# A change to a kernel

A Trainium2 kernel in raw Bass. Each change is traced through the code before it is run; then its result is given, and at the end why.

## The inputs

From the reference program:

~~~python
kernel_name = 'mk_gnn_preln_d4_gnn_r8_113cc4'
~~~

The reference program's inputs, by name, type and shape:

~~~text
x: float32 [12500, 64]
src: int32 [400000]
dst: int32 [400000]
edge_weight: float32 [400000]
L0_gnn_W1: float32 [128, 64]
L0_gnn_b1: float32 [64]
L0_gnn_W2: float32 [64, 64]
L0_gnn_b2: float32 [64]
L1_gnn_W: float32 [64, 64]
L1_gnn_b: float32 [64]
L2_gnn_W1: float32 [128, 64]
L2_gnn_b1: float32 [64]
L2_gnn_W2: float32 [128, 64]
L2_gnn_b2: float32 [64]
L3_gnn_W_self: float32 [64, 64]
L3_gnn_b_self: float32 [64]
L3_gnn_W_neigh: float32 [64, 64]
L3_gnn_b_neigh: float32 [64]
~~~

## The kernel

This version passes the check below. Parts that the changes do not touch are left out, as marked.

~~~python
import concourse.bass as bass
from concourse import mybir
from contextlib import ExitStack
N, E, D = 12500, 400000, 64
P = 128
TILES = -(-N // P)
ROWS = P * TILES
LANE = E // P
K = 25
R = 5
BLOCKS = LANE // K
# ... lines 12 to 18 stand in the diff
BEYOND = 2.0 * E
def build(nc, x, src, dst, edge_weight, l0_w1, l0_b1, l0_w2, l0_b2, l1_w, l1_b,
          l2_w1, l2_b1, l2_w2, l2_b2, l3_ws, l3_bs, l3_wn, l3_bn, out):
    f32, bf16, i32 = mybir.dt.float32, mybir.dt.bfloat16, mybir.dt.int32
    ALU, ACT, AX = mybir.AluOpType, mybir.ActivationFunctionType, mybir.AxisListType
    assert N <= ROWS and E == P * LANE and LANE == K * R * ITERS and BLOCKS == R * ITERS
    ctx = ExitStack()
    with ctx:
        def sb(name, shape, dt=f32):
            return ctx.enter_context(nc.sbuf_tensor(name, shape, dt))
# ... lines 29 to 31 left out
        def sem(name):
            if name not in sems:
                sems[name] = ctx.enter_context(nc.semaphore(name))
            return sems[name]
        def dram(name, shape, dt=f32):
            return nc.dram_tensor(name, shape, dt).ap()
        tab_edge_a = dram("tab_edge_a", (ROWS, D))
        tab_edge_b = dram("tab_edge_b", (ROWS, D))
# ... lines 40 to 42 left out
        tab_last = dram("tab_last", (ROWS, D))
        edge_rows = dram("edge_rows", (E, D))
        first_rows = dram("first_rows", (E, D))
        accs = [dram(f"acc{k}", (ROWS + P, D)) for k in range(ACC_SETS * ACC_PER_SET)]
        X = sb("X", [P, TILES, D])
        HM = sb("HM", [P, TILES, 2 * D])
        H, M = HM[:, :, 0:D], HM[:, :, D:2 * D]
        dst_f = sb("dst_f", [P, LANE])
        limit = dst_f
        keep = sb("keep", [P, LANE])
        ring = sb("ring", [P, R, K, D])
        fill = sb("fill", [P, R, K, D])
# ... lines 55 to 61 left out
        dup2 = sb("dup2", [P, K])
        dupjunk = sb("dupjunk", [P, 2, 4, P], bf16)
        hT = sb("hT", [P, 2, 512])
# ... lines 65 to 72 stand in the diff
        iota_i = sb("iota_i", [P, P], i32)
        iota_b = sb("iota_b", [P, P], bf16)
        colp_i = sb("colp_i", [P, 2], i32)
        lane0 = sb("lane0", [P, 1])
        spare = sb("spare", [P, 1])
        ones = sb("ones", [P, TILES])
        w_ab = sb("w_ab", [D, 2 * D])
        w_diag = sb("w_diag", [P, P])
# ... lines 81 to 86 stand in the diff
        stat = {n: sb("stat_" + n, [P, TILES]) for n in
                ("mean", "var", "rstd", "deg", "has", "incl", "nsrc", "ndst", "inv", "tmp")}
        eps = sb("eps", [P, 1])
        start_i = sb("start_i", [P, TILES], i32)
        end_i = sb("end_i", [P, TILES], i32)
        fix_i = sb("fix_i", [P, 1], i32)
        first_i = sb("first_i", [P, 1], i32)
        prev_i = sb("prev_i", [P, 1], i32)
        col = {n: sb("col_" + n, [P, 1]) for n in
               ("first", "prev", "cnt", "cont", "whole", "k", "contL", "offs", "tot")}
        krow = sb("krow", [D, P])
# ... lines 98 to 102 left out
        tp = [ps(f"tp{k}", [P, 512]) for k in range(2)]
        om = [ps(f"om{k}", [P, 512]) for k in range(2)]
        hist = ps("hist", [P, TILES])
# ... lines 106 to 109 left out
        nrows = lambda a: a.rearrange("(p t) f -> p t f", p=P)
# ... lines 111 to 113 left out
        def wait(e, name, n):
            if not (isinstance(n, int) and n <= 0):
                e.wait_ge(sem(name), n)
        def gate(e):
            e.sem_inc(sem("gate_" + e.engine.name), 1)
# ... lines 119 to 122 left out
        class Chain:
# ... lines 124 to 129 left out
            def clear(self):
                self.e.sem_clear(sem(self.name))
                self.n = 0
        def bcast(ap2, n=D):
# ... lines 134 to 189 stand in the diff
            chain(e.tensor_scalar(ti, val, 1.0 / TILES, None, ALU.mult))
            chain(e.tensor_copy(q, ti))
            chain(e.scalar_tensor_tensor(out=r, in0=q, scalar=-float(TILES), in1=val, op0=ALU.mult, op1=ALU.add))
            chain(e.tensor_scalar(t, r, 0.0, None, ALU.is_lt))
            chain(e.tensor_tensor(q, q, t, ALU.subtract))
            chain(e.scalar_tensor_tensor(out=r, in0=t, scalar=float(TILES), in1=r, op0=ALU.mult, op1=ALU.add))
            chain(e.tensor_scalar(t, r, float(TILES), None, ALU.is_ge))
            chain(e.tensor_tensor(q, q, t, ALU.add))
            chain(e.scalar_tensor_tensor(out=r, in0=t, scalar=-float(TILES), in1=r, op0=ALU.mult, op1=ALU.add))
        def onehots(e, name, base, groups):
            for g in range(groups):
                k = g % HBUF
                wait(e, name + "_used", base + g - HBUF + 1)
                for c in range(HG):
                    j = g * HG + c
                    e.tensor_scalar(oh_q[:, k, c, :], iota_b[:, :], hq[:, j:j + 1], None, ALU.is_equal)
                    last = e.tensor_scalar(oh_r[:, k, c, :], iota_b[:, 0:TILES], hr[:, j:j + 1], None, ALU.is_equal)
                last.then_inc(sem(name + "_made"), 1)
        def count_tensor(e, name, base, groups, first):
            for g in range(groups):
                k = g % HBUF
                wait(e, name + "_made", base + g + 1)
                for c in range(HG):
                    last = e.matmul(hist[:, :], oh_q[:, k, c, :], oh_r[:, k, c, :],
# ... lines 214 to 221 stand in the diff
            wait(e, f"indexed{r}", i * 16 + (l * 16 * ITERS + 16))
            gate(e)
            for j in range(K):
                e.indirect_dma_start(out=ring[:, r, j, :], out_offset=None, in_=table[:, :],
                                     in_offset=bass.IndirectOffsetOnAxis(ap=idx[:, r, j:j + 1], axis=0))\
                    .then_inc(sem(f"gathered{l}_{r}"), 16)
        def pass_index(e, l, i, r):
            wait(e, f"gathered{l}_{r}", i * (16 * K))
            if l == 0:
                gate(e)
                wait(e, "scanned", i * R + (r - R + 1))
            gate(e)
            e.dma_start(idx[:, r, :], src_l[:, bass.ds((i * R + r) * K, K)]).then_inc(sem(f"indexed{r}"), 16)
# ... lines 235 to 240 left out
        def scan_columns(e, chain, buf, r, mask, op0, op1, cols, other=None):
# ... lines 242 to 246 left out
        def sum_pass_vector(e, l):
            chain = Chain(e, "v_loop")
            def body(i):
                for r in range(R):
                    load_masks(e, chain, i, r)
                    wait(e, f"gathered{l}_{r}", i * (16 * K) + 16 * K)
                    scan_columns(e, chain, ring, r, mblk[:, 0, :], ALU.mult, ALU.add, range(K))
                    chain.clear()
                    e.sem_inc(sem("scanned"), 1)
            loop(e, body)
        def fix_tensor(e, l):
            e.wait_ge(sem("tailed"), l + 1)
            e.transpose(pa[0:D, 0:P], tail[:, :], ident[:, :]).then_inc(sem("tail_turned"), 1)
            e.wait_ge(sem("carried"), l + 1)
            e.transpose(pb[:, 0:D], carryT[:, 0:P], ident[0:D, 0:D]).then_inc(sem("carry_turned"), 1)
        def fix_vector(e, chain, l, op0, op1, row, colc):
            e.tensor_copy(tail[:, :], ring[:, R - 1, K - 1, :]).then_inc(sem("tailed"), 1)
            chain(e.memset(M, 0.0))
            e.sem_inc(sem("cleared"), 1)
            e.wait_ge(sem("tail_turned"), l + 1)
            e.tensor_tensor_scan(out=carryT[:, 1:P + 1], data0=row[:, :], data1=pa[0:D, 0:P], initial=0.0,
                                 op0=op0, op1=op1).then_inc(sem("carried"), 1)
            e.wait_ge(sem("carry_turned"), l + 1)
            e.wait_ge(sem("fix_read"), 16 * (l + 1))
            e.scalar_tensor_tensor(out=fixrow[:, :], in0=pb[:, 0:D], scalar=colc[:, 0:1], in1=fixrow[:, :],
                                   op0=op0, op1=op1).then_inc(sem("fix_made"), 1)
        def fix_gpsimd(e, l):
            for r in range(R):
                e.wait_ge(sem(f"stored{r}"), 16 * ITERS * (l + 1))
            e.indirect_dma_start(out=fixrow[:, :], out_offset=None, in_=edge_rows[:, :],
                                 in_offset=bass.IndirectOffsetOnAxis(ap=fix_i[:, 0:1], axis=0))\
                .then_inc(sem("fix_read"), 16)
            e.wait_ge(sem("fix_made"), l + 1)
            e.indirect_dma_start(out=edge_rows[:, :], out_offset=bass.IndirectOffsetOnAxis(ap=fix_i[:, 0:1], axis=0),
                                 in_=fixrow[:, :], in_offset=None).then_inc(sem("fix_written"), 16)
            e.wait_ge(sem("fix_written"), 16 * (l + 1))
            e.wait_ge(sem("cleared"), l + 1)
            for t in range(TILES):
                e.indirect_dma_start(out=M[:, t, :], out_offset=None, in_=edge_rows[:, :],
                                     in_offset=bass.IndirectOffsetOnAxis(ap=end_i[:, t:t + 1], axis=0),
                                     bounds_check=E - 1, oob_is_err=False).then_inc(sem(f"node_rows{l}"), 16)
        def first_rows_gpsimd(e, k, table):
            for t in range(TILES):
                e.indirect_dma_start(out=first_rows[:, :],
                                     out_offset=bass.IndirectOffsetOnAxis(ap=start_i[:, t:t + 1], axis=0),
                                     in_=H[:, t, :], in_offset=None,
                                     bounds_check=E - 1, oob_is_err=False).then_inc(sem(f"placed{k}"), 16)
            e.indirect_dma_start(out=lane_init[:, :], out_offset=None, in_=table[:, :],
                                 in_offset=bass.IndirectOffsetOnAxis(ap=first_i[:, 0:1], axis=0))\
                .then_inc(sem(f"lane_read{k}"), 16)
        def lane_start_sync(e, k):
            e.wait_ge(sem(f"placed{k}"), 16 * TILES)
# ... lines 299 to 317 left out
        def wait_slot_added(e, i, r):
            if not (isinstance(i, int) and i == 0):
                for s in range(ACC_SETS):
# ... lines 321 to 332 stand in the diff
            e.dma_start(X[0:P - 1, :, :], x[0:(P - 1) * TILES, :].rearrange("(p t) f -> p t f", t=TILES))\
                .then_inc(sem("x_in"), 16)
            e.dma_start(X[P - 1:P, 0:LAST_ROWS, :], x[(P - 1) * TILES:N, :].rearrange("(p t) f -> p t f", p=1))\
                .then_inc(sem("x_in"), 16)
            for tile, w in ((w_ab[:, 0:D], l0_w1[0:D, :]), (w_ab[:, D:2 * D], l0_w1[D:2 * D, :]),
                            (w_gcn[:, :], l1_w[:, :]), (w_hop1[:, :], l2_w1[:, :]), (w_hop2[:, :], l2_w2[:, :]),
                            (w_lastT[:, 0:D], l3_ws[:, :]), (w_lastT[:, D:2 * D], l3_wn[:, :]),
                            *((bias[n][:, :], brow(b)) for n, b in (
                                ("e1", l0_b1), ("e2", l0_b2), ("gcn", l1_b), ("hop1", l2_b1), ("hop2", l2_b2),
                                ("last", l3_bs), ("last2", l3_bn)))):
# ... lines 343 to 345 left out
            e.dma_start(w_diag[D:P, D:P], l0_w2[:, :]).then_inc(sem("w_in"), 16)
            e.dma_start(keep[:, :].bitcast(i32), dst_l).then_inc(sem("dst_in"), 16)
# ... lines 348 to 362 stand in the diff
            lane_start_sync(e, 0)
            e.wait_ge(sem("acc_zeroed"), 16 * len(accs))
            for r in range(R):
                load_fill(e, 0, 0, r)
            with e.Fori(1, ITERS) as i:
                for r in range(R):
# ... lines 369 to 382 stand in the diff
                    wait(e, "messages", (i * R + (r - R + 1)) * NL)
                    gate(e)
                    load_fill(e, 4, i, r)
                    e.dma_start(idx[:, r, :], src_l[:, bass.ds((i * R + r) * K, K)]).then_inc(sem(f"first4_{r}"), 16)
                    e.dma_start(wblk[:, r, :], w_l[:, bass.ds((i * R + r) * K, K)]).then_inc(sem(f"first4_{r}"), 16)
# ... lines 388 to 396 stand in the diff
            e.dma_start(out[(P - 1) * TILES:N, :].rearrange("(p t) f -> p t f", p=1), X[P - 1:P, 0:LAST_ROWS, :])\
                .then_inc(sem("x_out"), 16)
            e.wait_ge(sem("x_out"), 32)
        @block.gpsimd
        def _(e):
# ... lines 402 to 405 left out
            chain(e.affine_select(out=ident[:, :], in_=ident[:, :], compare_op=ALU.not_equal, fill=1.0,
                                  base=0, pattern=[[-1, P]], channel_multiplier=1))
            chain(e.affine_select(out=before[:, :], in_=before[:, :], compare_op=ALU.is_gt, fill=0.0,
                                  base=0, pattern=[[1, P]], channel_multiplier=-1))
            chain(e.affine_select(out=earlier[:, :], in_=earlier[:, :], compare_op=ALU.is_gt, fill=0.0,
                                  base=0, pattern=[[-1, P]], channel_multiplier=1))
            chain(e.iota(iota_i[:, :], pattern=[[1, P]], base=0, channel_multiplier=0))
# ... lines 413 to 423 stand in the diff
            with e.Fori(1, ITERS) as i:
                for r in range(R):
# ... lines 426 to 438 stand in the diff
                for r in range(R):
                    wait(e, "messages", (i * R + r) * NL + NL)
                    wait(e, "targets", i * R + (r + 1))
                    gate(e)
                    for g in range(K // ACC_PER_SET):
# ... lines 444 to 449 left out
                        for a in range(ACC_PER_SET):
                            j = g * ACC_PER_SET + a
                            e.indirect_dma_start(
                                out=accs[s * ACC_PER_SET + a][:, :],
                                out_offset=bass.IndirectOffsetOnAxis(ap=idx2[:, r, j:j + 1], axis=0),
# ... lines 455 to 458 left out
        def _(e):
            chain = Chain(e, "v_chain")
            e.memset(X[96:P, :, :], 0.0).then_inc(sem("x_padded"), 1)
            e.memset(w_diag[:, :], 0.0).then_inc(sem("diag_clear"), 1)
            e.memset(fill[:, :, :, :], 0.0).then_inc(sem("fill_clear"), 1)
            chain(e.memset(ring[:, R - 1, K - 1, :], 0.0))
            e.wait_ge(sem("const"), 1)
            chain(e.tensor_copy(iota_b[:, :], iota_i[:, :]))
            chain(e.tensor_copy(lane0[:, :], colp_i[:, 0:1]))
            chain(e.tensor_copy(spare[:, :], colp_i[:, 1:2]))
# ... lines 469 to 485 stand in the diff
            chain(e.tensor_copy(col["first"][:, :], first_i[:, :]))
            chain(e.tensor_copy(col["prev"][:, :], prev_i[:, :]))
# ... lines 488 to 503 stand in the diff
            chain(e.tensor_scalar(limit[:, :], limit[:, :], FULL, None, ALU.mult))
            chain(e.scalar_tensor_tensor(out=fix_i[:, :], in0=col["cnt"][:, :], scalar=-1.0, in1=lane0[:, :],
                                         op0=ALU.add, op1=ALU.add))
            chain(e.tensor_tensor(col["cont"][:, :], col["first"][:, :], col["prev"][:, :], ALU.is_equal))
            chain(e.tensor_scalar(col["whole"][:, :], col["cnt"][:, :], float(LANE), None, ALU.is_equal))
# ... lines 509 to 517 stand in the diff
            e.wait_ge(sem("offset"), 1)
            chain(e.tensor_copy(col["offs"][:, :], pa[:, 0:1]))
# ... lines 520 to 530 stand in the diff
            e.sem_inc(sem("degrees"), 1)
            def body0(i):
                for r in range(R):
                    b = i * R + r
                    load_masks(e, loop_chain, i, r)
                    loop_chain(e.tensor_copy(mblk[:, 1, :], limit[:, bass.ds(b * K, K)]))
                    wait(e, f"first0_{r}", i * 16 + 16)
                    scan_columns(e, loop_chain, fill, r, mblk[:, 0, :], ALU.mult, ALU.add, range(K))
                    e.sem_inc(sem("filled0"), 1)
                    wait(e, f"gathered0_{r}", i * (16 * K) + 16 * K)
                    loop_chain(e.tensor_tensor(ring[:, r, :, :], ring[:, r, :, :], fill[:, r, :, :], ALU.add))
                    e.sem_inc(sem("summed0"), 1)
# ... lines 543 to 545 left out
                    for q, cols in enumerate(MAXQ):
                        wait(e, "products0", b * NQ + (q + 1))
                        scan_columns(e, loop_chain, ring, r, mblk[:, 1, :], ALU.min, ALU.max, cols, om[q % 2])
                        e.sem_inc(sem("taken0"), 1)
                    loop_chain.clear()
                    e.sem_inc(sem("scanned"), 1)
            loop(e, body0)
            fix_vector(e, chain, 0, ALU.min, ALU.max, krowL, col["contL"])
            e.wait_ge(sem("hs_used"), LANE // HG)
            chain(e.tensor_scalar(stat["nsrc"][:, :], hist[:, :], 1.0, None, ALU.max))
            e.sem_inc(sem("degrees"), 1)
# ... lines 557 to 613 stand in the diff
                    load_masks(e, loop_chain, i, r)
                    wait(e, f"first4_{r}", i * 48 + 48)
                    loop_chain(e.tensor_copy(srcf[:, :], idx[:, r, :]))
                    e.sem_inc(sem("numbered"), 1)
                    scan_columns(e, loop_chain, fill, r, mblk[:, 0, :], ALU.mult, ALU.add, range(K))
                    e.sem_inc(sem("filled4"), 1)
                    for q, cols in enumerate(LASTQ):
# ... lines 621 to 624 left out
                        for k, j in enumerate(cols):
# ... lines 626 to 628 left out
                            last = e.scalar_tensor_tensor(out=dupjunk[:, q % 2, k, :], in0=row, scalar=srcf[:, j:j + 1],
                                                          in1=earlier[:, :], op0=ALU.is_equal, op1=ALU.mult,
                                                          accum_out=dupc[:, j:j + 1])
                        last.then_inc(sem("matched"), 1)
                    wait(e, "matched", b * NL + NL)
                    loop_chain(e.tensor_scalar(dup1[:, :], dupc[:, :], 0.0, None, ALU.is_gt))
                    loop_chain(e.tensor_scalar(dup2[:, :], srcf[:, :], -1.0, spare[:, 0:1], ALU.mult, ALU.add))
                    loop_chain(e.tensor_tensor(dup2[:, :], dup2[:, :], dup1[:, :], ALU.mult))
                    wait_slot_added(e, i, r)
                    loop_chain(e.tensor_tensor(idx2[:, r, :], dup2[:, :], srcf[:, :], ALU.add))
# ... lines 639 to 656 stand in the diff
                for r in range(R):
                    b = i * R + r
                    wait(e, "summed0", b + 1)
                    e.activation(ring[:, r, :, :], ring[:, r, :, :], ACT.Relu).then_inc(sem("relued0"), 1)
                    for q, cols in enumerate(MAXQ):
# ... lines 662 to 664 left out
                        e.activation(hT[0:rows, q % 2, 0:w], tp[q % 2][0:rows, 0:w], ACT.Copy)\
                            .then_inc(sem("copied0"), 1)
                    pass_store(e, 0, i, r)
# ... lines 668 to 682 stand in the diff
                    wait_slot_added(e, i, r)
                    for q, cols in enumerate(LASTQ):
                        wait(e, "products4", b * NL + (q + 1))
                        e.activation(ring[:, r, cols[0]:cols[-1] + 1, :],
# ... lines 687 to 701 stand in the diff
                .then_inc(sem("offset"), 1)
            e.wait_ge(sem("placeable"), 1)
            def body0(i):
                for r in range(R):
                    b = i * R + r
                    wait(e, "relued0", b + 1)
                    for q, cols in enumerate(MAXQ):
                        wait(e, "copied0", b * NQ + (q - 1))
                        gate(e)
                        for k, c in enumerate(pairs(cols)):
                            m = len(c) * D
                            last = e.transpose(tp[q % 2][0:m, k * P:(k + 1) * P],
                                               ring[:, r, c[0]:c[-1] + 1, :], ident[:, :])
                        last.then_inc(sem("turned0"), 1)
                        wait(e, "copied0", b * NQ + (q + 1))
                        wait(e, "taken0", b * NQ + (q - 1))
                        for k, c in enumerate(pairs(cols)):
                            m = len(c) * D
                            last = e.matmul(om[q % 2][:, k * P:k * P + m], hT[0:m, q % 2, k * P:(k + 1) * P],
                                            w_diag[0:m, 0:m], start=True, stop=True)
                        last.then_inc(sem("products0"), 1)
                    count_tensor(e, "hs", b * (K // HG), K // HG, isinstance(i, int) and r == 0)
            loop(e, body0)
# ... lines 725 to 732 stand in the diff
                for k, j in enumerate(cols):
                    last = e.matmul(tp[q % 2][:, k * P:(k + 1) * P], srcf[:, j:j + 1].broadcast_to([P, P]),
                                    ident[:, :], start=True, stop=True)
                last.then_inc(sem("spread"), 1)
            def body4(i):
                for r in range(R):
# ... lines 739 to 741 left out
                    for q, cols in enumerate(LASTQ):
# ... lines 743 to 748 left out
                        for k, j in enumerate(cols):
                            last = e.matmul(om[q % 2][:, k * D:(k + 1) * D], eqw[:, q % 2, k, :],
                                            fill[:, r, j, :], start=True, stop=True)
# ... lines 752 to 759 stand in the diff
def kernel(**inputs):
    import numpy as _np
# ... lines 762 to 773 left out
~~~

## The check

Each version is built for the chip and then run in the instruction-level simulator with its race detector on. The run must end, and the outputs must be finite and agree with the reference within bounds. A version can fail by a data race, a semaphore race, a deadlock, NaN or inf, wrong values, a read of memory that it has not written, or a refusal by the build. The simulator fills memory that was never written with NaN and refuses most reads of bytes that still belong to an earlier tile.

## Change 1, to the kernel above

~~~diff
--- before.py
+++ after.py
@@ -12,7 +12,10 @@
 ITERS = BLOCKS // R
 HG = 5
 HBUF = 5
-HCOLS = 125
+CHUNK = 25
+PIVOTS = LANE // CHUNK
+NT = 7
+NGROUPS = TILES // NT
 ACC_SETS, ACC_PER_SET = 2, 5
 FULL = 3.4028234663852886e38
 LAST_ROWS = N - (P - 1) * TILES
@@ -65,8 +68,9 @@
         eqw = sb("eqw", [P, 2, 4, P])
         oh_q = sb("oh_q", [P, HBUF, HG, P], bf16)
         oh_r = sb("oh_r", [P, HBUF, HG, TILES], bf16)
-        hq, hr, ht = (sb(n, [P, HCOLS]) for n in ("hq", "hr", "ht"))
-        hi = sb("hi", [P, HCOLS], i32)
+        hq, hr, ht = (sb(n, [P, PIVOTS]) for n in ("hq", "hr", "ht"))
+        hi = sb("hi", [P, PIVOTS], i32)
+        pivot = sb("pivot", [P, PIVOTS])
         ident = sb("ident", [P, P])
         before = sb("before", [P, P])
         earlier = sb("earlier", [P, P])
@@ -81,6 +85,13 @@
         w_gcn = sb("w_gcn", [D, D])
         w_hop1 = sb("w_hop1", [P, D])
         w_hop2 = sb("w_hop2", [P, D])
+        node_f = sb("node_f", [P, TILES + 1])
+        node_i = sb("node_i", [P, TILES + 1], i32)
+        chunk_f = sb("chunk_f", [P, TILES + 1])
+        chunk_i = sb("chunk_i", [P, TILES + 1], i32)
+        edge0 = sb("edge0", [P, TILES + 1])
+        chunk_last = sb("chunk_last", [P, CHUNK], i32)
+        less_last = sb("less_last", [P, CHUNK])
         w_lastT = sb("w_lastT", [D, 2 * D])
         w_last = sb("w_last", [P, D])
         bias = {n: sb("bias_" + n, [P, D]) for n in ("e1", "e2", "gcn", "hop1", "hop2", "last", "last2")}
@@ -134,56 +145,52 @@
             return ap2.unsqueeze(2).broadcast_to([P, ap2.shape[1], n])
         def brow3(b, n):
             return b.unsqueeze(1).broadcast_to([P, n, D])
-        MM = {}
-        NGRP = -(-TILES // 4)
-        def mm_base(name):
-            return MM.setdefault(name, len(MM)) * NGRP
-        for n_ in ("ab", "gcn", "hop1", "hop2", "last"):
-            mm_base(n_)
-        def mm_tensor(e, name, c0, c1, rhs, m):
-            b = mm_base(name)
+        SUB = [range(a, min(a + 4, NT)) for a in range(0, NT, 4)]
+        assert len(SUB) % 2 == 0 and TILES == NT * NGROUPS
+        MM = {n: k * NGROUPS * len(SUB) for k, n in enumerate(("ab", "gcn", "hop1", "hop2", "last"))}
+        def batches(name, g):
+            return [(MM[name] + g * len(SUB) + q, q % 2, [g * NT + t for t in ts]) for q, ts in enumerate(SUB)]
+        def mm_tensor(e, name, g, c0, c1, rhs, m):
             kd = c1 - c0
-            for g in range(NGRP):
-                ts_ = range(4 * g, min(4 * g + 4, TILES))
-                wait(e, "mm_copied", b + g - 1)
-                for k, t in enumerate(ts_):
-                    last = e.transpose(tp[g % 2][0:kd, k * P:(k + 1) * P], HM[:, t, c0:c1], ident[:, :])
+            for n, u, ts in batches(name, g):
+                wait(e, "mm_copied", n - 1)
+                for k, t in enumerate(ts):
+                    last = e.transpose(tp[u][0:kd, k * P:(k + 1) * P], HM[:, t, c0:c1], ident[:, :])
                 last.then_inc(sem("mm_turned"), 1)
-                wait(e, "mm_copied", b + g + 1)
-                wait(e, "mm_taken", b + g - 1)
-                for k, t in enumerate(ts_):
-                    last = e.matmul(om[g % 2][:, k * m:(k + 1) * m], hT[0:kd, g % 2, k * P:(k + 1) * P],
+                wait(e, "mm_copied", n + 1)
+                wait(e, "mm_taken", n - 1)
+                for k, t in enumerate(ts):
+                    last = e.matmul(om[u][:, k * m:(k + 1) * m], hT[0:kd, u, k * P:(k + 1) * P],
                                     rhs, start=True, stop=True)
                 last.then_inc(sem("mm_done"), 1)
-        def mm_scalar(e, name, kd):
-            b = mm_base(name)
-            for g in range(NGRP):
-                n = min(4, TILES - 4 * g)
-                wait(e, "mm_turned", b + g + 1)
-                wait(e, "mm_done", b + g - 1)
-                e.activation(hT[0:kd, g % 2, 0:n * P], tp[g % 2][0:kd, 0:n * P], ACT.Copy)\
+        def mm_scalar(e, name, g, kd):
+            for n, u, ts in batches(name, g):
+                wait(e, "mm_turned", n + 1)
+                wait(e, "mm_done", n - 1)
+                e.activation(hT[0:kd, u, 0:len(ts) * P], tp[u][0:kd, 0:len(ts) * P], ACT.Copy)\
                     .then_inc(sem("mm_copied"), 1)
-        def mm_vector(e, chain, name, m, take):
-            b = mm_base(name)
-            for g in range(NGRP):
-                n = min(4, TILES - 4 * g)
-                wait(e, "mm_done", b + g + 1)
-                take(om[g % 2][:, 0:n * m].rearrange("p (n m) -> p n m", n=n), 4 * g, n)\
+        def mm_vector(e, name, g, m, take):
+            for n, u, ts in batches(name, g):
+                wait(e, "mm_done", n + 1)
+                take(om[u][:, 0:len(ts) * m].rearrange("p (n m) -> p n m", n=len(ts)), ts[0], len(ts))\
                     .then_inc(sem("mm_taken"), 1)
-            e.wait_ge(sem("mm_taken"), b + NGRP)
-        def norm_vector(e, chain, l):
-            chain(e.tensor_reduce(out=stat["mean"][:, :], in_=X[:, :, :], op=ALU.add, axis=AX.X))
-            chain(e.tensor_scalar(stat["mean"][:, :], stat["mean"][:, :], 1.0 / D, None, ALU.mult))
-            chain(e.tensor_tensor(H, X[:, :, :], bcast(stat["mean"][:, :]), ALU.subtract))
-            chain(e.tensor_tensor(M, H, H, ALU.mult))
-            e.tensor_reduce(out=stat["var"][:, :], in_=M, op=ALU.add, axis=AX.X).then_inc(sem("var"), 1)
-            e.wait_ge(sem("std"), l + 1)
-            chain(e.reciprocal(stat["rstd"][:, :], stat["tmp"][:, :]))
-            chain(e.scalar_tensor_tensor(out=H, in0=H, scalar=0.0, in1=bcast(stat["rstd"][:, :]),
-                                         op0=ALU.max, op1=ALU.mult))
-        def norm_scalar(e, l):
-            e.wait_ge(sem("var"), l + 1)
-            e.activation(stat["tmp"][:, :], stat["var"][:, :], ACT.Sqrt, bias=eps[:, 0:1], scale=1.0 / D)\
+            e.wait_ge(sem("mm_taken"), n + 1)
+        def norm_vector(e, chain, l, g):
+            ts = slice(g * NT, (g + 1) * NT)
+            xs, h, m = X[:, ts, :], H[:, ts, :], M[:, ts, :]
+            mean, var, rstd = (stat[n][:, ts] for n in ("mean", "var", "rstd"))
+            chain(e.tensor_reduce(out=mean, in_=xs, op=ALU.add, axis=AX.X))
+            chain(e.tensor_scalar(mean, mean, 1.0 / D, None, ALU.mult))
+            chain(e.tensor_tensor(h, xs, bcast(mean), ALU.subtract))
+            chain(e.tensor_tensor(m, h, h, ALU.mult))
+            e.tensor_reduce(out=var, in_=m, op=ALU.add, axis=AX.X).then_inc(sem("var"), 1)
+            e.wait_ge(sem("std"), l * NGROUPS + g + 1)
+            chain(e.reciprocal(rstd, rstd))
+            chain(e.scalar_tensor_tensor(out=h, in0=h, scalar=0.0, in1=bcast(rstd), op0=ALU.max, op1=ALU.mult))
+        def norm_scalar(e, l, g):
+            ts = slice(g * NT, (g + 1) * NT)
+            e.wait_ge(sem("var"), l * NGROUPS + g + 1)
+            e.activation(stat["rstd"][:, ts], stat["var"][:, ts], ACT.Sqrt, bias=eps[:, 0:1], scale=1.0 / D)\
                 .then_inc(sem("std"), 1)
         def divide(e, chain, val, n):
             q, r, t, ti = hq[:, 0:n], hr[:, 0:n], ht[:, 0:n], hi[:, 0:n]
@@ -214,8 +221,7 @@
                                     start=first and g == 0 and c == 0, stop=c == HG - 1,
                                     skip_group_check=True)
                 last.then_inc(sem(name + "_used"), 1)
-        HGRP = HCOLS // HG
-        HITERS = LANE // HCOLS
+        PGRP = PIVOTS // HG
         def gather_slot(e, l, i, r, table):
             wait(e, "scanned", i * R + (l * BLOCKS + r - R + 2))
             wait(e, f"stored{r}", i * 16 + l * 16 * ITERS)
@@ -321,12 +327,15 @@
                     upto = len(range(s, (r + 1) * K // ACC_PER_SET, ACC_SETS))
                     wait(e, f"added{s}", i * (16 * ACC_PER_SET * SET_GROUPS[s])
                          - 16 * ACC_PER_SET * (SET_GROUPS[s] - upto))
-        def acc_buf(k):
-            if k == 0:
-                return M
-            t = ring if k % 2 else fill
-            return t[:, :, :, :].rearrange("p r k f -> p (r k) f")[:, 0:TILES, :]
+        def acc_buf(g, k):
+            t = (ring if g % 2 else fill)[:, :, :, :].rearrange("p r k f -> p (r k) f")
+            return t[:, k * NT:(k + 1) * NT, :]
         block = ctx.enter_context(nc.Block())
+        def store_table(e, l, table):
+            for g in range(NGROUPS):
+                ts = slice(g * NT, (g + 1) * NT)
+                e.wait_ge(sem("table_made"), (l - 1) * NGROUPS + g + 1)
+                e.dma_start(nrows(table)[:, ts, :], H[:, ts, :]).then_inc(sem(f"tab{l}"), 16)
         @block.sync
         def _(e):
             e.wait_ge(sem("x_padded"), 1)
@@ -348,15 +357,17 @@
             e.wait_ge(sem("const"), 1)
             e.dma_start(prev_i[1:P, :], dst_l[0:P - 1, LANE - 1:LANE], allow_slow_non_contiguous=True)\
                 .then_inc(sem("dst_in"), 16)
+            for r in range(R):
+                pass_index(e, 0, 0, r)
+            for g in range(NGROUPS):
+                ts = slice(g * NT, (g + 1) * NT)
+                e.wait_ge(sem("ab_made"), g + 1)
+                e.dma_start(nrows(tab_edge_b)[:, ts, :], M[:, ts, :]).then_inc(sem("tab0"), 16)
+            e.dma_start(nrows(tab_edge_a), H).then_inc(sem("tab_a"), 16)
             e.wait_ge(sem("fill_clear"), 1)
             zero = fill[:, :, :, :].rearrange("p r k f -> p (r k) f")
             for c in range(0, LANE, R * K):
                 e.dma_start(lrows(first_rows)[:, c:c + R * K, :], zero).then_inc(sem("zeroed"), 16)
-            e.wait_ge(sem("ab_made"), 1)
-            e.dma_start(nrows(tab_edge_b), M).then_inc(sem("tab0"), 16)
-            e.dma_start(nrows(tab_edge_a), H).then_inc(sem("tab0"), 16)
-            for r in range(R):
-                pass_index(e, 0, 0, r)
             for a in accs:
                 e.dma_start(a.rearrange("(p t) f -> p t f", p=P), zero[:, 0:TILES + 1, :])\
                     .then_inc(sem("acc_zeroed"), 16)
@@ -369,14 +380,12 @@
                     pass_index(e, 0, i, r)
                     load_fill(e, 0, i, r)
             for l, table in ((1, tab_gcn), (2, tab_hop1), (3, tab_hop2)):
-                e.wait_ge(sem("table_made"), l)
-                e.dma_start(nrows(table), H).then_inc(sem(f"tab{l}"), 16)
+                store_table(e, l, table)
                 def body(i):
                     for r in range(R):
                         pass_index(e, l, i, r)
                 loop(e, body)
-            e.wait_ge(sem("table_made"), 4)
-            e.dma_start(nrows(tab_last), H).then_inc(sem("tab4"), 16)
+            store_table(e, 4, tab_last)
             lane_start_sync(e, 1)
             def body4(i):
                 for r in range(R):
@@ -388,9 +397,11 @@
             loop(e, body4)
             for s in range(ACC_SETS):
                 e.wait_ge(sem(f"added{s}"), 16 * ACC_PER_SET * SET_GROUPS[s] * ITERS)
-            for k, a in enumerate(accs):
-                wait(e, "acc_summed", k - 2)
-                e.dma_start(acc_buf(k), nrows(a[0:ROWS, :])).then_inc(sem(f"acc_in{k}"), 16)
+            for g in range(NGROUPS):
+                ts = slice(g * NT, (g + 1) * NT)
+                wait(e, "aggregated", 3 * NGROUPS + g - 1)
+                for k, a in enumerate(accs):
+                    e.dma_start(acc_buf(g, k), nrows(a[0:ROWS, :])[:, ts, :]).then_inc(sem(f"acc_in{g % 2}"), 16)
             e.wait_ge(sem("x_final"), 1)
             e.dma_start(out[0:(P - 1) * TILES, :].rearrange("(p t) f -> p t f", t=TILES), X[0:P - 1, :, :])\
                 .then_inc(sem("x_out"), 16)
@@ -413,11 +424,19 @@
             chain(e.iota(colp_i[:, 0:1], pattern=[[0, 1]], base=0, channel_multiplier=LANE))
             chain(e.iota(colp_i[:, 1:2], pattern=[[0, 1]], base=ROWS, channel_multiplier=1))
             chain(e.memset(prev_i[:, :], -1))
+            chain(e.iota(node_i[:, :], pattern=[[1, TILES + 1]], base=0, channel_multiplier=TILES))
             e.sem_inc(sem("const"), 1)
-            e.wait_ge(sem("tab0"), 32)
+            e.wait_ge(sem("tab0"), 16 * NGROUPS)
             for r in range(R - 1):
                 gather_slot(e, 0, 0, r, tab_edge_b)
+            e.wait_ge(sem("chunked"), 1)
+            for t in range(TILES + 1):
+                e.indirect_dma_start(
+                    out=M[:, t, 0:CHUNK].bitcast(i32) if t < TILES else chunk_last[:, :], out_offset=None,
+                    in_=dst.rearrange("(c k) -> c k", k=CHUNK),
+                    in_offset=bass.IndirectOffsetOnAxis(ap=chunk_i[:, t:t + 1], axis=0)).then_inc(sem("chunks_in"), 16)
             e.wait_ge(sem("placeable"), 1)
+            e.wait_ge(sem("tab_a"), 16)
             e.wait_ge(sem("zeroed"), 16 * (LANE // (R * K)))
             first_rows_gpsimd(e, 0, tab_edge_a)
             gather_slot(e, 0, 0, R - 1, tab_edge_b)
@@ -426,13 +445,13 @@
                     gather_slot(e, 0, i, r, tab_edge_b)
             fix_gpsimd(e, 0)
             for l, table in ((1, tab_gcn), (2, tab_hop1), (3, tab_hop2)):
-                e.wait_ge(sem(f"tab{l}"), 16)
+                e.wait_ge(sem(f"tab{l}"), 16 * NGROUPS)
                 def body(i):
                     for r in range(R):
                         gather_slot(e, l, i, r, table)
                 loop(e, body)
                 fix_gpsimd(e, l)
-            e.wait_ge(sem("tab4"), 16)
+            e.wait_ge(sem("tab4"), 16 * NGROUPS)
             first_rows_gpsimd(e, 1, tab_last)
             e.wait_ge(sem("acc_zeroed"), 16 * len(accs))
             def body4(i):
@@ -469,17 +488,21 @@
             chain(e.memset(ones[:, :], 1.0))
             chain(e.memset(carryT[:, :], 0.0))
             chain(e.memset(eps[:, :], 1e-5))
-            e.wait_ge(sem("x_in"), 32)
-            norm_vector(e, chain, 0)
+            chain(e.tensor_copy(node_f[:, :], node_i[:, :]))
             e.wait_ge(sem("w_in"), 16 * 16)
             chain(e.tensor_tensor(w_ab[:, 0:D], w_ab[:, 0:D], w_ab[:, D:2 * D], ALU.subtract))
             chain(e.tensor_tensor(bias["last"][:, :], bias["last"][:, :], bias["last2"][:, :], ALU.add))
-            e.sem_inc(sem("normed"), 1)
             def take_ab(p, t, n):
                 e.tensor_tensor(H[:, t:t + n, :], p[:, :, 0:D], brow3(bias["e1"][:, :], n), ALU.add)
                 return e.tensor_copy(M[:, t:t + n, :], p[:, :, D:2 * D])
-            mm_vector(e, chain, "ab", 2 * D, take_ab)
-            e.sem_inc(sem("ab_made"), 1)
+            e.wait_ge(sem("x_in"), 32)
+            for g in range(NGROUPS + 1):
+                if g < NGROUPS:
+                    norm_vector(e, chain, 0, g)
+                    e.sem_inc(sem("normed"), 1)
+                if g:
+                    mm_vector(e, "ab", g - 1, 2 * D, take_ab)
+                    e.sem_inc(sem("ab_made"), 1)
             e.wait_ge(sem("dst_in"), 32)
             chain(e.tensor_copy(first_i[:, :], keep[:, 0:1].bitcast(i32)))
             chain(e.tensor_copy(dst_f[:, :], keep[:, :].bitcast(i32)))
@@ -488,16 +511,9 @@
             chain(e.tensor_tensor(keep[:, 1:LANE], dst_f[:, 1:LANE], dst_f[:, 0:LANE - 1], ALU.is_equal))
             chain(e.memset(keep[:, 0:1], 0.0))
             loop_chain = Chain(e, "v_loop")
-            def count(i):
-                divide(e, loop_chain, dst_f[:, bass.ds(i * HCOLS, HCOLS)], HCOLS)
-                onehots(e, "hd", i * HGRP, HGRP)
-                wait(e, "hd_made", i * HGRP + HGRP)
-                gate(e)
-                loop_chain.clear()
-            count(0)
-            with e.Fori(1, HITERS) as i:
-                count(i)
-            e.wait_ge(sem("hd_used"), LANE // HG)
+            chain(e.tensor_copy(pivot[:, :], dst_f[:, 0:LANE:CHUNK]))
+            divide(e, chain, pivot[:, :], PIVOTS)
+            onehots(e, "hd", 0, PGRP)
             chain(e.tensor_scalar(oh_q[:, :, :, :].rearrange("p a b c -> p (a b c)")[:, 0:LANE], dst_f[:, :], col["first"][:, 0:1], 0.0, ALU.is_equal, ALU.add,
                                   accum_out=col["cnt"][:, :]))
             chain(e.tensor_scalar(limit[:, :], keep[:, :], 2.0, -1.0, ALU.mult, ALU.add))
@@ -509,9 +525,7 @@
             chain(e.tensor_tensor(col["k"][:, :], col["whole"][:, :], col["cont"][:, :], ALU.mult))
             chain(e.tensor_scalar(col["contL"][:, :], col["cont"][:, :], 2.0, -1.0, ALU.mult, ALU.add))
             chain(e.tensor_scalar(col["contL"][:, :], col["contL"][:, :], FULL, None, ALU.mult))
-            chain(e.tensor_copy(stat["deg"][:, :], hist[:, :]))
-            chain(e.tensor_scalar(stat["has"][:, :], stat["deg"][:, :], 0.0, None, ALU.is_gt))
-            chain(e.tensor_tensor_scan(out=stat["incl"][:, :], data0=ones[:, :], data1=stat["deg"][:, :],
+            chain(e.tensor_tensor_scan(out=stat["incl"][:, :], data0=ones[:, :], data1=hist[:, :],
                                        initial=0.0, op0=ALU.mult, op1=ALU.add))
             chain(e.tensor_copy(col["tot"][:, :], stat["incl"][:, TILES - 1:TILES]))
             e.sem_inc(sem("counted"), 1)
@@ -520,11 +534,25 @@
             chain(e.tensor_copy(krow[:, :], pb[0:D, :]))
             chain(e.tensor_scalar(krowL[:, :], krow[:, :], 2.0, -1.0, ALU.mult, ALU.add))
             chain(e.tensor_scalar(krowL[:, :], krowL[:, :], FULL, None, ALU.mult))
-            chain(e.tensor_scalar(stat["incl"][:, :], stat["incl"][:, :], col["offs"][:, 0:1], None, ALU.add))
+            chain(e.tensor_copy(chunk_f[:, 0:1], col["offs"][:, :]))
+            chain(e.tensor_scalar(chunk_f[:, 1:TILES + 1], stat["incl"][:, :], col["offs"][:, 0:1], None, ALU.add))
+            chain(e.tensor_scalar(chunk_f[:, :], chunk_f[:, :], -1.0, 0.0, ALU.add, ALU.max))
+            chain(e.tensor_copy(chunk_i[:, :], chunk_f[:, :]))
+            e.sem_inc(sem("chunked"), 1)
+            e.wait_ge(sem("chunks_in"), 16 * (TILES + 1))
+            mc = M[:, :, 0:CHUNK]
+            chain(e.tensor_tensor(mc, mc.bitcast(i32), bcast(node_f[:, 0:TILES], CHUNK), ALU.is_lt))
+            chain(e.tensor_reduce(out=edge0[:, 0:TILES], in_=mc, op=ALU.add, axis=AX.X))
+            chain(e.tensor_scalar(less_last[:, :], chunk_last[:, :], node_f[:, TILES:TILES + 1], None, ALU.is_lt))
+            chain(e.tensor_reduce(out=edge0[:, TILES:TILES + 1], in_=less_last[:, :], op=ALU.add, axis=AX.X))
+            chain(e.scalar_tensor_tensor(out=edge0[:, :], in0=chunk_f[:, :], scalar=float(CHUNK), in1=edge0[:, :],
+                                         op0=ALU.mult, op1=ALU.add))
+            chain(e.tensor_tensor(stat["deg"][:, :], edge0[:, 1:TILES + 1], edge0[:, 0:TILES], ALU.subtract))
+            chain(e.tensor_scalar(stat["has"][:, :], stat["deg"][:, :], 0.0, None, ALU.is_gt))
             chain(e.tensor_scalar(stat["tmp"][:, :], stat["has"][:, :], -BEYOND, BEYOND, ALU.mult, ALU.add))
-            chain(e.tensor_tensor(stat["incl"][:, :], stat["incl"][:, :], stat["tmp"][:, :], ALU.add))
-            chain(e.tensor_tensor(start_i[:, :], stat["incl"][:, :], stat["deg"][:, :], ALU.subtract))
-            chain(e.tensor_scalar(end_i[:, :], stat["incl"][:, :], -1.0, None, ALU.add))
+            chain(e.tensor_tensor(start_i[:, :], stat["tmp"][:, :], edge0[:, 0:TILES], ALU.add))
+            chain(e.scalar_tensor_tensor(out=end_i[:, :], in0=stat["tmp"][:, :], scalar=-1.0,
+                                         in1=edge0[:, 1:TILES + 1], op0=ALU.add, op1=ALU.add))
             e.sem_inc(sem("placeable"), 1)
             chain(e.tensor_scalar(stat["deg"][:, :], stat["deg"][:, :], 1.0, None, ALU.max))
             chain(e.reciprocal(stat["inv"][:, :], stat["deg"][:, :]))
@@ -557,57 +585,56 @@
             e.wait_ge(sem("rooted"), 2)
             chain(e.reciprocal(stat["nsrc"][:, :], stat["nsrc"][:, :]))
             chain(e.reciprocal(stat["ndst"][:, :], stat["ndst"][:, :]))
-            e.wait_ge(sem("node_rows0"), 16 * TILES)
-            chain(e.tensor_tensor(M, M, brow3(bias["e2"][:, :], TILES), ALU.add))
-            chain(e.tensor_tensor(H, M, M, ALU.subtract))
-            chain(e.scalar_tensor_tensor(out=H.bitcast(i32), in0=H, scalar=0.0, in1=bcast(stat["has"][:, :]),
-                                         op0=ALU.is_equal, op1=ALU.mult))
-            chain(e.tensor_tensor(M, M, X[:, :, :], ALU.add))
-            chain(e.copy_predicated(X[:, :, :], H.bitcast(i32), M))
-            norm_vector(e, chain, 1)
-            chain(e.tensor_tensor(H, H, bcast(stat["nsrc"][:, :]), ALU.mult))
-            e.sem_inc(sem("table_made"), 1)
+            for g in range(NGROUPS):
+                ts = slice(g * NT, (g + 1) * NT)
+                h, m, xs = H[:, ts, :], M[:, ts, :], X[:, ts, :]
+                e.wait_ge(sem("node_rows0"), 16 * NT * (g + 1) if g + 1 < NGROUPS else 16 * TILES)
+                chain(e.tensor_tensor(m, m, brow3(bias["e2"][:, :], NT), ALU.add))
+                chain(e.tensor_tensor(h, m, m, ALU.subtract))
+                chain(e.scalar_tensor_tensor(out=h.bitcast(i32), in0=h, scalar=0.0, in1=bcast(stat["has"][:, ts]),
+                                             op0=ALU.is_equal, op1=ALU.mult))
+                chain(e.tensor_tensor(m, m, xs, ALU.add))
+                chain(e.copy_predicated(xs, h.bitcast(i32), m))
+                norm_vector(e, chain, 1, g)
+                chain(e.tensor_tensor(h, h, bcast(stat["nsrc"][:, ts]), ALU.mult))
+                e.sem_inc(sem("table_made"), 1)
             sum_pass_vector(e, 1)
-            fix_vector(e, chain, 1, ALU.mult, ALU.add, krow, col["cont"])
-            e.wait_ge(sem("node_rows1"), 16 * TILES)
-            chain(e.tensor_tensor(M, M, bcast(stat["ndst"][:, :]), ALU.mult))
-            e.sem_inc(sem("aggregated"), 1)
             def take_gcn(p, t, n):
                 h, xs = H[:, t:t + n, :], X[:, t:t + n, :]
                 chain(e.tensor_tensor(h, p, brow3(bias["gcn"][:, :], n), ALU.add))
                 chain(e.scalar_tensor_tensor(out=h, in0=h, scalar=0.01, in1=h, op0=ALU.mult, op1=ALU.max))
                 return e.tensor_tensor(xs, xs, h, ALU.add)
-            mm_vector(e, chain, "gcn", D, take_gcn)
-            norm_vector(e, chain, 2)
-            e.sem_inc(sem("table_made"), 1)
-            sum_pass_vector(e, 2)
-            fix_vector(e, chain, 2, ALU.mult, ALU.add, krow, col["cont"])
-            e.wait_ge(sem("node_rows2"), 16 * TILES)
-            chain(e.tensor_tensor(M, M, bcast(stat["inv"][:, :]), ALU.mult))
-            e.sem_inc(sem("aggregated"), 1)
             def take_hop1(p, t, n):
                 h = H[:, t:t + n, :]
                 chain(e.tensor_tensor(h, p, brow3(bias["hop1"][:, :], n), ALU.add))
                 return e.tensor_scalar(h, h, 0.0, None, ALU.max)
-            mm_vector(e, chain, "hop1", D, take_hop1)
-            e.sem_inc(sem("table_made"), 1)
-            sum_pass_vector(e, 3)
-            fix_vector(e, chain, 3, ALU.mult, ALU.add, krow, col["cont"])
-            e.wait_ge(sem("node_rows3"), 16 * TILES)
-            chain(e.tensor_tensor(M, M, bcast(stat["inv"][:, :]), ALU.mult))
-            e.sem_inc(sem("aggregated"), 1)
             def take_add(name):
                 def take(p, t, n):
                     h, xs = H[:, t:t + n, :], X[:, t:t + n, :]
                     chain(e.tensor_tensor(h, p, brow3(bias[name][:, :], n), ALU.add))
                     return e.tensor_tensor(xs, xs, h, ALU.add)
                 return take
-            mm_vector(e, chain, "hop2", D, take_add("hop2"))
+            def nodes(l, name, factor, take, norm):
+                fix_vector(e, chain, l, ALU.mult, ALU.add, krow, col["cont"])
+                for g in range(NGROUPS + 1):
+                    if g < NGROUPS:
+                        ts = slice(g * NT, (g + 1) * NT)
+                        e.wait_ge(sem(f"node_rows{l}"), 16 * NT * (g + 1))
+                        chain(e.tensor_tensor(M[:, ts, :], M[:, ts, :], bcast(stat[factor][:, ts]), ALU.mult))
+                        e.sem_inc(sem("aggregated"), 1)
+                    if g:
+                        mm_vector(e, name, g - 1, D, take)
+                        if norm is not None:
+                            norm_vector(e, chain, norm, g - 1)
+                        e.sem_inc(sem("table_made"), 1)
+            nodes(1, "gcn", "ndst", take_gcn, 2)
+            sum_pass_vector(e, 2)
+            nodes(2, "hop1", "inv", take_hop1, None)
+            sum_pass_vector(e, 3)
+            nodes(3, "hop2", "inv", take_add("hop2"), 3)
             e.wait_ge(sem("w_turned"), 1)
             chain(e.tensor_copy(w_last[:, :], pa[:, 0:D]))
             e.sem_inc(sem("w_copied"), 1)
-            norm_vector(e, chain, 3)
-            e.sem_inc(sem("table_made"), 1)
             def body4(i):
                 for r in range(R):
                     b = i * R + r
@@ -639,18 +666,24 @@
                     loop_chain.clear()
                     e.sem_inc(sem("targets"), 1)
             loop(e, body4)
-            e.wait_ge(sem("acc_in0"), 16)
-            for k in range(1, len(accs)):
-                e.wait_ge(sem(f"acc_in{k}"), 16)
-                chain(e.tensor_tensor(M, M, acc_buf(k), ALU.add))
-                e.sem_inc(sem("acc_summed"), 1)
-            e.sem_inc(sem("aggregated"), 1)
-            mm_vector(e, chain, "last", D, take_add("last"))
+            for g in range(NGROUPS + 1):
+                if g < NGROUPS:
+                    m = M[:, g * NT:(g + 1) * NT, :]
+                    e.wait_ge(sem(f"acc_in{g % 2}"), 16 * len(accs) * (g // 2 + 1))
+                    chain(e.tensor_tensor(m, acc_buf(g, 0), acc_buf(g, 1), ALU.add))
+                    for k in range(2, len(accs)):
+                        chain(e.tensor_tensor(m, m, acc_buf(g, k), ALU.add))
+                    e.sem_inc(sem("aggregated"), 1)
+                if g:
+                    mm_vector(e, "last", g - 1, D, take_add("last"))
             e.sem_inc(sem("x_final"), 1)
         @block.scalar
         def _(e):
-            norm_scalar(e, 0)
-            mm_scalar(e, "ab", D)
+            for g in range(NGROUPS + 1):
+                if g < NGROUPS:
+                    norm_scalar(e, 0, g)
+                if g:
+                    mm_scalar(e, "ab", g - 1, D)
             e.wait_ge(sem("degrees"), 1)
             e.activation(stat["ndst"][:, :], stat["deg"][:, :], ACT.Sqrt).then_inc(sem("rooted"), 1)
             def body0(i):
@@ -668,15 +701,17 @@
             loop(e, body0)
             e.wait_ge(sem("degrees"), 2)
             e.activation(stat["nsrc"][:, :], stat["nsrc"][:, :], ACT.Sqrt).then_inc(sem("rooted"), 1)
-            for l, name, kd in ((1, "gcn", D), (2, "hop1", 2 * D), (3, "hop2", 2 * D)):
-                if l < 3:
-                    norm_scalar(e, l)
+            for g in range(NGROUPS):
+                norm_scalar(e, 1, g)
+            for l, name, kd, norm in ((1, "gcn", D, 2), (2, "hop1", 2 * D, None), (3, "hop2", 2 * D, 3)):
                 def body(i):
                     for r in range(R):
                         pass_store(e, l, i, r)
                 loop(e, body)
-                mm_scalar(e, name, kd)
-            norm_scalar(e, 3)
+                for g in range(NGROUPS):
+                    mm_scalar(e, name, g, kd)
+                    if norm is not None:
+                        norm_scalar(e, norm, g)
             def body4(i):
                 for r in range(R):
                     b = i * R + r
@@ -687,15 +722,15 @@
                                      om[q % 2][:, 0:len(cols) * D].rearrange("p (k f) -> p k f", f=D), ACT.Copy)\
                             .then_inc(sem("messages"), 1)
             loop(e, body4)
-            mm_scalar(e, "last", 2 * D)
+            for g in range(NGROUPS):
+                mm_scalar(e, "last", g, 2 * D)
         @block.tensor
         def _(e):
             e.wait_ge(sem("const"), 1)
-            e.wait_ge(sem("normed"), 1)
-            mm_tensor(e, "ab", 0, D, w_ab[:, :], 2 * D)
-            count_tensor(e, "hd", 0, HGRP, True)
-            with e.Fori(1, HITERS) as i:
-                count_tensor(e, "hd", i * HGRP, HGRP, False)
+            for g in range(NGROUPS):
+                e.wait_ge(sem("normed"), g + 1)
+                mm_tensor(e, "ab", g, 0, D, w_ab[:, :], 2 * D)
+            count_tensor(e, "hd", 0, PGRP, True)
             e.wait_ge(sem("counted"), 1)
             e.matmul(pa[:, 0:1], before[:, :], col["tot"][:, :], start=True, stop=True)
             e.matmul(pb[0:D, :], col["k"][:, 0:1].broadcast_to([P, D]), ident[:, :], start=True, stop=True)\
@@ -725,8 +760,9 @@
             fix_tensor(e, 0)
             for l, name, c0, rhs in ((1, "gcn", D, w_gcn), (2, "hop1", 0, w_hop1), (3, "hop2", 0, w_hop2)):
                 fix_tensor(e, l)
-                e.wait_ge(sem("aggregated"), l)
-                mm_tensor(e, name, c0, 2 * D, rhs[:, :], D)
+                for g in range(NGROUPS):
+                    e.wait_ge(sem("aggregated"), (l - 1) * NGROUPS + g + 1)
+                    mm_tensor(e, name, g, c0, 2 * D, rhs[:, :], D)
             e.transpose(pa[:, 0:D], w_lastT[:, :], ident[0:D, 0:D]).then_inc(sem("w_turned"), 1)
             def spread(b, q, cols):
                 wait(e, "matched", b * NL + (q + 1 - back(q)))
@@ -752,8 +788,9 @@
                         last.then_inc(sem("products4"), 1)
             loop(e, body4)
             e.wait_ge(sem("w_copied"), 1)
-            e.wait_ge(sem("aggregated"), 4)
-            mm_tensor(e, "last", 0, 2 * D, w_last[:, :], D)
+            for g in range(NGROUPS):
+                e.wait_ge(sem("aggregated"), 3 * NGROUPS + g + 1)
+                mm_tensor(e, "last", g, 0, 2 * D, w_last[:, :], D)
 _INS = ["x", "src", "dst", "edge_weight", "L0_gnn_W1", "L0_gnn_b1", "L0_gnn_W2", "L0_gnn_b2", "L1_gnn_W",
         "L1_gnn_b", "L2_gnn_W1", "L2_gnn_b1", "L2_gnn_W2", "L2_gnn_b2", "L3_gnn_W_self", "L3_gnn_b_self",
         "L3_gnn_W_neigh", "L3_gnn_b_neigh"]
~~~

### Trace

1. Hunks in order.
   - Constants: HCOLS goes; CHUNK=25, PIVOTS=125, NT=7, NGROUPS=14 come in.
   - SBUF: hq/hr/ht/hi sized PIVOTS; new pivot, node_f/i, chunk_f/i, edge0, chunk_last, less_last.
   - mm_* and norm_* work per group of 7 tiles over tp/om/hT and mm_turned/copied/done/taken, var/std.
   - PGRP=25 replaces HGRP and HITERS.
   - acc_buf(g,k) takes slices of ring or fill; store_table is per group.
   - Sync: pass_index is earlier, tab0 and tab_a are split, acc_in is keyed by parity.
   - GpSimd: node_i iota, 99 chunk gathers on chunks_in, tab waits of 16*NGROUPS.
   - Vector: pipelined first norm; the count loop becomes one pivot count; degrees come from edge0; nodes() waits on parts of node_rows; the final sum is grouped.
   - Scalar and tensor loops follow.

2. Shapes. TILES = ceil(12500/128) = 98 = 7*14. LANE = 3125, PIVOTS = 125, PGRP = 125/5 = 25. SUB is range(0,4) and range(4,7), length 2, so each group uses buffers u=0,1. MM steps by 28 batches. For "ab" g=0, n=0,1; g=13, n=26,27; "gcn" starts at 28. These agree.

3. Is the mm pipeline safe across groups? For batch n, the transpose into tp[u] waits mm_copied >= n-1, so batch n-2 is copied; the matmul waits mm_copied >= n+1 and mm_taken >= n-1; the scalar copy into hT waits mm_done >= n-1. With n=2: copied 1, taken 1, done 1, all naming batch 0 on the same buffer. Closed.

4. Does the pipelined first norm deadlock? Vector runs norm 0, normed=1, norm 1, normed=2, then mm_vector(0). Scalar runs norm 0, norm 1, then mm_scalar(0). Tensor waits normed >= 1. The last trip g=14 has only mm of group 13. The orders match. In nodes(), vector does aggregated 0, aggregated 1, mm 0, norm 0; scalar does mm 0, norm 0; no cycle.

5. Who writes H and M before the table stores? take_ab writes H, then M; mm_vector ends with wait mm_taken >= n+1, then ab_made rises. H's add of the last batch was issued before the M copy on the same engine, and only the copy carries the increment. ScalarE and VectorE queues are strict FIFO by the Trainium skill (PSUM page), and the passing take_ab had the same pair, so the change adds nothing there.

6. Are the chunk gathers ordered against M? The tab0 store reads M; GpSimd waits tab0 >= 224, all 14 stores, then chunked, before writing M[:, t, 0:25]. chunk_i is written by a chained copy before chunked. Vector waits chunks_in >= 16*99, all of them. node_f[:, 98] is written from node_i after const. Chunk index: inclusive pivot count minus 1, clamped at 0, at most 15999, in bounds for 400000/25 = 16000. The arithmetic holds: edge0 = 25*chunk + number smaller in the chunk.

7. The pivot count. Vector now runs
   `divide(e, chain, pivot[:, :], PIVOTS)`, `onehots(e, "hd", 0, PGRP)`, then directly
   `chain(e.tensor_scalar(oh_q[:, :, :, :].rearrange(...)[:, 0:LANE], dst_f[:, :], ...`.
   The removed block ended with `e.wait_ge(sem("hd_used"), LANE // HG)`. What remains that waits on hd_used?

8. Inside onehots the wait is base + g - HBUF + 1. g=0..4: values -4..0, skipped. g=5: 1, slot 0. g=12: 8, slot 2. g=24: 20, slot 4. So after the last group vector knows only that 20 of 25 groups have been consumed. Groups 20 to 24, in slots 0 to 4, may still be unread by the tensor engine.

9. What does the next instruction touch? oh_q holds 5*5*128 = 3200 bf16 per partition; the output covers elements 0 to 3124: slots 0 to 3 in full and slot 4 to 565 of 640. TensorE reads those slots in `e.matmul(hist[:, :], oh_q[:, k, c, :], oh_r[:, k, c, :]` after hd_made >= g+1. That wait orders matmuls after the one-hots, not before this overwrite. Chain is built on vector's own semaphore v_chain, and its hidden body takes only engine and name, so the printed lines show no tie to hd_used. The matmuls of group 24 start only after hd_made=25, which is the last one-hot's completion; the overwrite may start at that same moment.

10. Is there a later closing wait for hist? The same stretch replaces the deg copy with `tensor_tensor_scan(... data1=hist[:, :]`. Between onehots and this scan stand only vector chain instructions; the tensor engine waits for `counted`, which vector raises after the scan, so that wait orders the other way. No wait for hd_used >= 25 precedes the scan. TensorE's writes of groups 20 to 24 into the hist bank and VectorE's read of it are unordered. The Trainium skill's PSUM page requires semaphore guarding by bank and quadrant between these engines. The finding: two unordered pairs between TensorE and VectorE, oh_q and hist.

11. Could the hs counting hide it? It uses hs_used and comes after counted. It offers nothing.

12. node_rows. fix_gpsimd issues 98 gathers, all on node_rows{l}; vector waits 16*7*(g+1), 112 first, with later gathers in flight. The Trainium skill's DMA page warns that two in-flight DMAs sharing a semaphore let a partial count pass before the earlier data lands. This is a second fault candidate, a semaphore matter, but it comes after body0, much later than the hd count.

13. acc_in: group g+2 is issued only after aggregated >= 3*14+g+1, meaning group g is summed, so the wait 160*(g//2+1) covers only its own parity's DMAs. acc_buf k=9 ends at 70 of 125 rows. Closed.

14. Space: growth is pivot 500 bytes, five arrays of 396, two of 100, about 2.7 KB; the printed tensors total roughly 201 KB against 208 KiB usable. Some lines are left out, so the total is not exact, but no refusal follows from what is printed.

15. Weighing. The lost hd_used wait leaves oh_q and the hist bank unordered on every schedule as far as happens-before goes, and it is met before the node_rows waits. Its timing makes stale counts possible too, but the detector should report the unordered access first. The forecast is a data race at the pivot count.

Verdict before the run: it fails with a data race (chance of passing: 5 in 100).

### Result

The version failed with a data race.

~~~text
RaceCondition: Single-core race (core 0)
WRITE(oh_q) without proper synchronization with prior op READ(oh_q) which is PE instruction #297, but this WRITE is only synchronized with PE instructions through #296.
Prior Instruction I-17094 :  PE Matmult wait:S[hd_made]>=21 out=[dt.float32@hist_set:[[98, 128], [1, 98]]] in=[dt.bfloat16@oh_r_set:[[2450, 128], [1, 98]], dt.bfloat16@oh_q_set:[[3200, 128], [1, 128]]] start_tensor_calc=False stop_tensor_calc=False tile_size=(128, 128) tile_position=(0, 0) 
Current Instruction I-7957 : DVE TensorScalarPtr out=[dt.bfloat16@oh_q_set:[[3200, 128], [1, 3125]], dt.float32@col_cnt_set:[[1, 128], [1, 1]]] in=[dt.float32@dst_f_set:[[3125, 128], [1, 3125]], dt.float32@col_first_set:[[1, 128], [1, 1]], 0] op0=AluOpType.is_equal reverse0=False op1=AluOpType.add reverse1=False apply_transpose=False is_tensor_scalar_addr=False is_scalar_tensor_tensor=False is_tensor_tensor_scan=False negate_second_output=False  update:S[v_chain]++1
~~~

## Trying a fix

Steps 8 to 10 found it: the PE Matmult waiting `hd_made>=21` reads `oh_q` for group 20, while the DVE write knows only 20 groups consumed. `hd_used` must reach PGRP before `oh_q` and `hist` are touched. Step 12's shared `node_rows{l}` needs one semaphore per group.

~~~diff
--- before.py
+++ after.py
@@ -291,5 +291,5 @@
                 e.indirect_dma_start(out=M[:, t, :], out_offset=None, in_=edge_rows[:, :],
                                      in_offset=bass.IndirectOffsetOnAxis(ap=end_i[:, t:t + 1], axis=0),
-                                     bounds_check=E - 1, oob_is_err=False).then_inc(sem(f"node_rows{l}"), 16)
+                                     bounds_check=E - 1, oob_is_err=False).then_inc(sem(f"node_rows{t // NT}"), 16)
         def first_rows_gpsimd(e, k, table):
             for t in range(TILES):
@@ -515,4 +515,5 @@
             divide(e, chain, pivot[:, :], PIVOTS)
             onehots(e, "hd", 0, PGRP)
+            e.wait_ge(sem("hd_used"), PGRP)
             chain(e.tensor_scalar(oh_q[:, :, :, :].rearrange("p a b c -> p (a b c)")[:, 0:LANE], dst_f[:, :], col["first"][:, 0:1], 0.0, ALU.is_equal, ALU.add,
                                   accum_out=col["cnt"][:, :]))
@@ -589,5 +590,5 @@
                 ts = slice(g * NT, (g + 1) * NT)
                 h, m, xs = H[:, ts, :], M[:, ts, :], X[:, ts, :]
-                e.wait_ge(sem("node_rows0"), 16 * NT * (g + 1) if g + 1 < NGROUPS else 16 * TILES)
+                e.wait_ge(sem(f"node_rows{g}"), 16 * NT)
                 chain(e.tensor_tensor(m, m, brow3(bias["e2"][:, :], NT), ALU.add))
                 chain(e.tensor_tensor(h, m, m, ALU.subtract))
@@ -620,5 +621,5 @@
                     if g < NGROUPS:
                         ts = slice(g * NT, (g + 1) * NT)
-                        e.wait_ge(sem(f"node_rows{l}"), 16 * NT * (g + 1))
+                        e.wait_ge(sem(f"node_rows{g}"), 16 * NT * (l + 1))
                         chain(e.tensor_tensor(M[:, ts, :], M[:, ts, :], bcast(stat[factor][:, ts]), ALU.mult))
                         e.sem_inc(sem("aggregated"), 1)
~~~

All 25 groups are consumed before `oh_q` is overwritten and `hist` is scanned; TensorE needs nothing later from VectorE to get there, so no deadlock. Each `node_rows` wait now counts every increment issued so far on its semaphore, and the next layer's increments follow `cleared`, hence that wait. The names grow from 4 to 14, likely within the 256 on the core, of which some are reserved. The remaining risk is another fault that the early stop hid in the regrouped norms or the final sum. Chance of passing: 77 in 100.

The patched version passed the check.

The run confirms that the combined patch passes in the simulator; the patched version was not run on a chip. The `hd_used` wait cures the reported race and gives up the overlap of the last five groups' matmuls with the `oh_q` scratch write. The `node_rows` hunks were not tested alone: they keep the overlap by groups, and no run showed that the check needed them.

## Why change 1 failed

In the passing kernel `e.wait_ge(sem("hd_used"), LANE // HG)`, that is 625, protected the scratch write and the read of `hist`; the change removed it with the `count` loop.

The deciding rule is in the Trainium skill's overview: engines run independently, and unsynchronised access to the same memory is a real hazard. A chip may count from overwritten one-hots, or collide on the `hist` bank. How often timing spares it was not run.

The trace in hindsight. The forecast was right. Steps 7 to 9 decided it. Step 9 leaned on the unseen Chain body; the message settles that doubt, since I-7957 only updates `v_chain` and is ordered through #296. Step 10's `hist` pair was not reported by the failing run, but the code leaves it unordered as well.

Step 12's partial counts on the shared `node_rows{l}` were not reached by that run. A later gather's increment on one DMA engine is ordered neither after the wait nor after the counted increments of another engine, so the count could be filled early. The patched version does not have that fault.

Step 14 says "roughly 201 KB". The printed tensors add up to 202,916 bytes, about 198 KiB, and lines are left out; no refusal followed.

To carry over. When a change removes or replaces code that holds waits, list the waits removed with it, and check that each access they ordered between engines is still ordered: here, that the last ring-buffer groups are consumed before their slots are reused as scratch or the accumulated result is read.
